# A change to a kernel

A Trainium2 kernel in Tile. Each change is traced through the code before it is run; then its result is given, and at the end why.

## The inputs

From the reference program:

~~~python
kernel_name = 'mk_prb_d4_jaxref_r8_f3f353'
~~~

The reference program's inputs, by name, type and shape:

~~~text
L0_attn_x: float32 [4, 256, 512]
L0_attn_wq: float32 [512, 512]
L0_attn_wk: float32 [512, 512]
L0_attn_wv: float32 [512, 512]
L0_attn_wo: float32 [512, 512]
L0_ffn_gate_qweight: int32 [64, 1376]
L0_ffn_gate_scales: float16 [4, 1376]
L0_ffn_gate_zeros: int32 [4, 172]
L0_ffn_up_qweight: int32 [64, 1376]
L0_ffn_up_scales: float16 [4, 1376]
L0_ffn_up_zeros: int32 [4, 172]
L0_ffn_down_qweight: int32 [172, 512]
L0_ffn_down_scales: float16 [11, 512]
L0_ffn_down_zeros: int32 [11, 64]
L1_attn_bv_q: float32 [4, 128]
L1_attn_bv_k: float32 [4, 128]
L1_attn_bv_v: float32 [4, 128]
L1_ffn_W: float32 [512, 512]
L1_ffn_b: float32 [512]
L1_ffn_A: float32 [64, 512]
L1_ffn_B: float32 [512, 64]
L1_ffn_gate_w: float32 [4, 512]
L1_ffn_gate_b: float32 [4]
L2_attn_Wqkv: float32 [6144, 512]
L2_attn_Wo: float32 [512, 4096]
L2_ffn_W_base: float32 [512, 512]
L2_ffn_b_base: float32 [512]
L2_ffn_A_w: float32 [16, 512]
L2_ffn_B_w: float32 [512, 16]
L2_ffn_router_w: float32 [8, 512]
L2_ffn_cores: float32 [8, 16, 16]
L3_attn_Wq: float32 [4096, 512]
L3_attn_bq: float32 [4096]
L3_attn_Wk: float32 [1024, 512]
L3_attn_bk: float32 [1024]
L3_attn_Wv: float32 [1024, 512]
L3_attn_bv: float32 [1024]
L3_attn_Wo: float32 [512, 4096]
L3_attn_M: float32 [8, 128, 128]
L3_attn_z: float32 [8, 128]
L3_ffn_weight_packed: int32 [131072]
L3_ffn_scale: float32 [512, 1]
L3_ffn_zero_point: float32 [512, 1]
L3_ffn_bias: float32 [512]
~~~

## The kernel

This version passes the check below. Parts that the changes do not touch are left out, as marked.

~~~python
from contextlib import ExitStack, contextmanager
import numpy as np
import concourse.bass as bass
import concourse.tile as tile
from concourse import mybir
from concourse.masks import make_identity, make_causal_mask
from concourse._compat import with_exitstack
F32 = mybir.dt.float32
F16 = mybir.dt.float16
I32 = mybir.dt.int32
F32R = mybir.dt.float32r
AF = mybir.ActivationFunctionType
ALU = mybir.AluOpType
AX = mybir.AxisListType
PSUM = bass.MemoryType.PSUM
P = 128
B, T, C = 4, 256, 512
NT = B * T // P
NC = C // P
NEG = -1e30
# ... lines 21 to 30 stand in the diff
RANK, EXPERTS = 16, 8
L3_HEADS, L3_G = 8, 4
ME = P + 1
@with_exitstack
def block_stack(ctx: ExitStack, tc: tile.TileContext, d: dict, out: bass.AP):
    nc = tc.nc
    const = ctx.enter_context(tc.tile_pool(name="const", bufs=1))
    small = ctx.enter_context(tc.tile_pool(name="small", bufs=4))
    lnp = ctx.enter_context(tc.tile_pool(name="lnp", bufs=2))
    banks = {}
    @contextmanager
    def psum_banks(name, **tags):
        with tc.tile_pool(name=name, bufs=1, space=PSUM) as pool:
            banks.update(pool=pool, tags=tags)
            yield
    def ps(tag, shape, name):
        return banks["pool"].tile(shape, F32, tag=tag, name=name, bufs=banks["tags"][tag])
    def bc(ap, axis, n):
        v = ap.unsqueeze(axis)
        shape = list(v.shape)
        shape[axis] = n
        return v.to_broadcast(shape)
    def add_bias(name, pool):
        row = pool.tile([P, C], F32, name=name + "_row")
        nc.gpsimd.dma_start(out=row, in_=bc(d[name], 0, P))
        for t in range(NT):
            nc.gpsimd.tensor_tensor(x_sb[:, t, :], x_sb[:, t, :], row, ALU.add)
    def load(pool, name, dtype=F32, eng=None):
        src = d[name]
        t = pool.tile(list(src.shape), dtype, tag=name, name=name + "_sb")
        (eng or nc.sync).dma_start(out=t, in_=src)
        return t
    def evac(i, dst, src):
        if i % 2:
            nc.scalar.copy(dst, src)
        else:
            nc.vector.tensor_copy(dst, src)
    def halves(pool, src, shape, name):
        hi = pool.tile(shape, F32R, tag="hi", name=name + "_hi")
        lo = pool.tile(shape, F32R, tag="lo", name=name + "_lo")
        nc.scalar.copy(hi, src)
        nc.vector.tensor_tensor(lo, src, hi.bitcast(F32), ALU.subtract)
        return hi, lo
    x_sb = const.tile([P, NT, C], F32, name="x_sb")
    def load_x(t):
        eng = nc.sync if t % 2 == 0 else nc.scalar
        eng.dma_start(out=x_sb[:, t, :], in_=d["x"][t * P : (t + 1) * P, :])
    for t in range(2):
        load_x(t)
    xT = const.tile([P, NC, B * T], F32, name="xT")
# ... lines 81 to 98 left out
    def normed(t, moments, patterns):
        xn = lnp.tile([P, C], F32, tag="xn", name=f"xn_{t}")
        dst, src = xn, x_sb[:, t, :]
        if patterns:
            before, after, sizes = patterns
            dst = xn.rearrange(after, **sizes)
            src = src.rearrange(before, **sizes)
# ... lines 106 to 112 left out
    def norm(patterns=None, keep=None):
# ... lines 114 to 121 left out
    def softmax(smp, s0, s1):
        p0 = smp.tile([P, 2, P], F32, tag="p0", name="p0")
        p1 = smp.tile([P, 2, 2 * P], F32, tag="p1", name="p1")
        nc.vector.tensor_tensor(p0, s0, bc(cmask[:, P : 2 * P], 1, 2), ALU.add)
        nc.vector.tensor_tensor(p1, s1, bc(cmask, 1, 2), ALU.add)
        return normalised(p0, p1)
    def normalised(p0, p1):
        nm = small.tile([P, 4], F32, tag="nm", name="nm")
        sums = small.tile([P, 4], F32, tag="sums", name="sums")
        nc.vector.tensor_reduce(nm[:, 0:2], p0, AX.X, ALU.max, negate=True)
        nc.vector.tensor_reduce(nm[:, 2:4], p1, AX.X, ALU.max, negate=True)
        for i in range(4):
            p = (p0 if i < 2 else p1)[:, i % 2, :]
            nc.scalar.activation(
                p, p, AF.Exp, bias=nm[:, i : i + 1], scale=1.0, accum_out=sums[:, i : i + 1]
            )
        rs = small.tile([P, 4], F32, tag="rs", name="rs")
        nc.vector.reciprocal(rs, sums)
        nc.gpsimd.tensor_tensor(p0, p0, bc(rs[:, 0:2], 2, P), ALU.mult)
        nc.gpsimd.tensor_tensor(p1, p1, bc(rs[:, 2:4], 2, 2 * P), ALU.mult)
        return p0, p1
    def transposed(smp, p0, p1):
        t0 = ps("T", [P, 2, 2 * P], "pT0")
# ... lines 145 to 148 left out
        nc.scalar.copy(q0, t0)
        t1 = ps("T", [P, 2, P], "pT1")
# ... lines 151 to 155 left out
    def layer0_attention(hook, aside):
        with (
            tc.tile_pool(name="a0w", bufs=1) as wp,
            tc.tile_pool(name="a0", bufs=2) as ap,
            tc.tile_pool(name="a0s", bufs=8) as smp,
            psum_banks("ps_a0", A=4, T=2, H=2),
        ):
            wq, wk = (wp.tile([P, NC, C], F32, name=n + "_sb") for n in ("wq", "wk"))
            first, second = slice(0, C // 2), slice(C // 2, C)
            nc.sync.dma_start(out=wq[:, :, first], in_=d["wq"][:, :, first])
            nc.scalar.dma_start(out=wk[:, :, first], in_=d["wk"][:, :, first])
            rope = load(wp, "rope0")
            swap = load(wp, "swap0", eng=nc.scalar)
            eo = load(wp, "eo0", eng=nc.scalar)
            for t in range(2, NT):
                load_x(t)
            nc.sync.dma_start(out=wq[:, :, second], in_=d["wq"][:, :, second])
            nc.scalar.dma_start(out=wk[:, :, second], in_=d["wk"][:, :, second])
            wv, wo = load(wp, "wv"), load(wp, "wo")
            vbuf = []
            for i in range(2):
                v = wp.tile([P, 2, 2, L0_PAIRS, 32], F32, name=f"v0_{i}")
# ... lines 178 to 184 stand in the diff
            mom = moments(range(2, NT))
            halves = [ps("H", [P, 2, T], f"half_{i}") for i in range(2)]
            halves = [x[:, i, :] for x in halves for i in range(2)]
            turns = []
            def hb():
                turns.append(0)
                return halves[len(turns) * 2 % 4 + len(turns) // 2 % 2]
            due = {}
            def at(h, *fs):
                due.setdefault(h, []).extend(fs)
            def turn(h, b):
                for k, t in enumerate((2 * b, 2 * b + 1)):
                    had = {}
                    def half(c0, t=t, had=had):
                        tp = had[c0] = hb().rearrange("p (c i) -> p c i", c=2)
                        for c in range(2):
                            f = slice((c0 + c) * P, (c0 + c + 1) * P)
                            nc.tensor.transpose(tp[:, c, :], had["xn"][:, f], ident)
                    def copy(c0, t=t, had=had):
                        evac(c0 // 2, xT[:, c0 : c0 + 2, t * P : (t + 1) * P], had[c0])
                    at(h, lambda t=t, had=had: had.update(xn=normed(t, mom, patterns)))
                    for c0 in (0, 2):
                        at(h + 2 + 2 * k, lambda c0=c0, f=half: f(c0))
                        at(h + 3 + 2 * k, lambda c0=c0, f=copy: f(c0))
            class Batch:
                def __init__(self, b):
                    self.b, self.cols = b, slice(b * T, (b + 1) * T)
                    self.qT = ap.tile([P, NC, T], F32, tag="qT", name=f"qT_{b}")
                    self.kT = ap.tile([P, NC, 2, T], F32, tag="kT", name=f"kT_{b}")
                    self.oT = ap.tile([P, NC, T], F32, tag="oT", name=f"oT_{b}")
                    self.v = vbuf[b % 2]
                def features(self, h, qk, blk):
                    had = {}
                    name = f"{self.b}_{qk}_{blk}"
                    def product():
                        pq = had["pq"] = hb()
                        for c in range(NC):
                            nc.tensor.matmul(
                                pq,
                                lhsT=(wq, wk)[qk][:, c, blk * P : (blk + 1) * P],
                                rhs=xT[:, c, self.cols],
                                start=c == 0,
                                stop=c == NC - 1,
                            )
                    def rotary():
                        for k, n in ((1, "qs"), (0, "qc")):
                            had[n] = ap.tile([P, T], F32, tag=n, name=n + name, bufs=3)
                            nc.vector.tensor_tensor(had[n], had["pq"], rope[:, 2 * qk + k, :], ALU.mult)
                    def rotate():
                        had["rot"] = hb()
                        nc.tensor.matmul(had["rot"], lhsT=swap, rhs=had["qs"], start=True, stop=True)
                    def add():
                        if qk == 0:
                            dst = self.qT[:, blk, :]
                        else:
                            dst = had["kk"] = ap.tile([P, T], F32, tag="kk", name="kk" + name)
                        nc.vector.tensor_tensor(dst, had["rot"], had["qc"], ALU.add)
                    def split():
                        dst, kk = self.kT[:, blk], had["kk"]
                        nc.scalar.activation(dst[:, 0, :], kk, AF.Copy, scale=eo[:, 0:1])
                        nc.vector.tensor_scalar(dst[:, 1, :], kk, eo[:, 1:2], None, ALU.mult)
# ... lines 246 to 251 left out
                def values(self, h, tt, half):
                    had = {}
                    def product():
                        pv = had["pv"] = hb()
                        t = 2 * self.b + tt
                        for c in range(NC):
                            nc.tensor.matmul(
                                pv,
                                lhsT=xT[:, c, t * P : (t + 1) * P],
                                rhs=wv[:, c, half * (C // 2) : (half + 1) * (C // 2)],
                                start=c == 0,
                                stop=c == NC - 1,
                            )
# ... lines 265 to 271 left out
                def output(self, h, tt, half):
                    had = {}
                    f = slice(half * (C // 2), (half + 1) * (C // 2))
                    def product():
                        po = had["po"] = hb()
                        for c in range(NC):
                            nc.tensor.matmul(
                                po,
                                lhsT=self.oT[:, c, tt * P : (tt + 1) * P],
                                rhs=wo[:, c, f],
                                start=c == 0,
                                stop=c == NC - 1,
                            )
                    def add():
                        xs = x_sb[:, 2 * self.b + tt, f]
                        nc.vector.tensor_tensor(xs, xs, had["po"], ALU.add)
                    at(h, product)
                    at(h + 1, add)
            rows = [slice(32 * i, 32 * i + 32) for i in range(4)]
            class Block:
                def __init__(self, u, blk):
                    self.u, self.blk = u, blk
                    self.p, self.keys = [], []
# ... lines 295 to 297 left out
                    self.s = [ps("A", [P, 2, n], f"s{part}_{self.blk}_{i}") for i in range(4)]
# ... lines 299 to 306 left out
                def masked(self, part, i):
# ... lines 308 to 313 left out
                                smp.tile([P, 2, 2], F32, tag="sums", name="sums"),
# ... lines 315 to 317 left out
                    p1, p0, nm, _, _ = self.p[i]
                    for e in range(2):
                        nc.vector.tensor_tensor_reduce(
# ... lines 321 to 323 left out
                            scale=-1.0,
# ... lines 325 to 329 left out
                def exponentials(self, e, i):
                    p1, p0, nm, sums, _ = self.p[i]
                    for part, p in ((1, p1), (0, p0)):
                        nc.scalar.activation(
# ... lines 334 to 337 left out
                            scale=-1.0,
                            accum_out=sums[:, e, part : part + 1],
                        )
                def normalise(self, e, i):
                    p1, p0, _, sums, rs = self.p[i]
# ... lines 343 to 350 left out
                def transpose(self, e, i):
                    p1, p0 = self.p[i][:2]
                    tp = ps("T", [P, 3, P], "pT")
                    for k, src in enumerate((p0[:, e, :], p1[:, e, 0:P], p1[:, e, P:T])):
                        nc.tensor.transpose(tp[:, k, :], src, ident)
                    self.turned = tp
                def copied(self, e, i):
                    self.keys.append(smp.tile([P, 3, P], F32, tag="keys", name="keys"))
# ... lines 359 to 372 left out
                def gathered(self, e, av):
                    dst = self.u.oT[:, self.blk, :]
# ... lines 375 to 391 left out
            for h in range(-20, -4):
                for f in due.pop(h, ()):
                    f()
            blocks = []
            E = mybir.EngineType
            with tc.manual_schedule(engines={E.PE, E.DVE, E.Activation, E.Pool}):
                def start(part, n):
                    if part:
                        blocks.append(Block(batches[n // NC], n % NC))
                    blocks[n].scores(part)
                for part in (1, 0):
                    start(part, 0)
                    for i in range(4):
                        blocks[0].masked(part, i)
                for h in range(end + 20):
                    n, s = divmod(h, 8)
                    b, k = divmod(h, span)
                    if k == 2 and b + 1 < B:
                        turn(h, b + 1)
                        batches.append(Batch(b + 1))
# ... lines 412 to 419 left out
                    if k == 17 and 1 <= b < B or h == end:
                        for i in range(4):
                            batches[b - 1].output(h + (2 if h < end else 1) * i, i // 2, i % 2)
                    part = int(s < 4)
                    if s % 4 == 0 and n + 1 < N:
                        start(part, n + 1)
                    if s % 4 == 0 and 8 <= h < len(heads) + 8:
                        m, e, _ = heads[h - 8]
                        av = blocks[m].values(e)
                        at(h + 1, lambda m=m, e=e, av=av: blocks[m].gathered(e, av))
                    if h < len(heads):
                        blocks[n].exponentials(*heads[h][1:])
                    if 1 <= h <= len(heads):
                        m, e, i = heads[h - 1]
                        blocks[m].normalise(e, i)
                    if n + 1 < N:
                        blocks[n + 1].masked(part, s % 4)
                    if 4 <= h < len(heads) + 4:
                        m, e, i = heads[h - 4]
                        blocks[m].copied(e, i)
                    if 3 <= h < len(heads) + 3:
                        m, e, i = heads[h - 3]
# ... lines 442 to 448 stand in the diff
        q = pool.tile(shape, I32, tag="nib", name=name)
        nc.vector.tensor_scalar(
# ... lines 451 to 586 stand in the diff
                        rhs=wd[:, k, :],
# ... lines 588 to 596 stand in the diff
        nc.vector.tensor_scalar(hard, hard, 2.0, -1.0, ALU.mult, ALU.add)
        nc.vector.tensor_tensor(hard, hard, mean.to_broadcast(shape), ALU.mult)
        nc.vector.tensor_tensor(hard, hard, w, ALU.subtract)
        nc.vector.tensor_tensor(hard, hard, w, ALU.add)
        return hard
    def layer1(w):
        with (
            tc.tile_pool(name="l1", bufs=1) as lp,
            tc.tile_pool(name="l1s", bufs=2) as sp,
            psum_banks("ps_l1s", A=2, V=2, M=2, T=2),
        ):
            H = L1_HEADS
            full = lp.tile([P, P], F32, name="full")
            nc.gpsimd.memset(full, 1.0)
            mag = lp.tile([P, 2, H], F32, name="mag")
            nc.scalar.activation(mag, w["bqk"], AF.Abs)
            pm = ps("M", [P, 2, H], "alpha")
            nc.tensor.matmul(pm, lhsT=full, rhs=mag, start=True, stop=True)
            alpha = lp.tile([P, 2, H], F32, name="alpha_qk")
            nc.vector.tensor_scalar(alpha, pm, 1.0 / P, None, ALU.mult)
            qk = signs(lp, w["bqk"], alpha, [P, 2, H], "qk")
            bind = lp.tile([P, H], F32, name="bind")
            nc.vector.tensor_tensor(bind, qk[:, 0, :], qk[:, 1, :], ALU.mult)
            alpha_v = lp.tile([P, H, 1], F32, name="alpha_v")
            nc.vector.tensor_reduce(
                alpha_v[:, :, 0], w["bv"], AX.X, ALU.add, apply_absolute_value=True
            )
            nc.vector.tensor_scalar(alpha_v, alpha_v, 1.0 / P, None, ALU.mult)
            vbind = signs(lp, w["bv"], alpha_v, [P, H, P], "v")
            vbind = vbind.rearrange("p h d -> p (h d)")
            val = lp.tile([P, NT, C], F32, name="val")
            norm(
                keep=lambda t, xn: nc.gpsimd.tensor_tensor(val[:, t, :], xn, vbind, ALU.mult),
            )
            qry = lp.tile([P, H, B * T], F32, name="qry")
            for half in range(2):
                cols = slice(half * 512, half * 512 + 512)
                for h in range(H):
                    nc.vector.tensor_scalar(
                        qry[:, h, cols], xT[:, h, cols], bind[:, h : h + 1], None, ALU.mult
                    )
            lowT = lp.tile([MAX_R + 1, B * T], F32, name="lowT")
            nc.gpsimd.memset(lowT[MAX_R : MAX_R + 1, :], 1.0)
            for g in range(NT // 4):
                n = MAX_R + 4
                pr = ps("M", [P, 4, n], f"rank_{g}")
                for i in range(4):
                    t = 4 * g + i
                    for c in range(NC):
                        nc.tensor.matmul(
                            pr[:, i, :],
                            lhsT=xT[:, c, t * P : (t + 1) * P],
                            rhs=w["rank"][:, c, :],
                            start=c == 0,
                            stop=c == NC - 1,
# ... lines 652 to 671 left out
                tp = ps("T", [MAX_R, 4, P], f"lowT_{g}")
# ... lines 673 to 679 left out
                s0 = ps("A", [P, 2, 2 * P], f"l1s0_{b}_{hp}")
                s1 = ps("A", [P, 2, P], f"l1s1_{b}_{hp}")
# ... lines 682 to 713 left out
            def outputs(b, att):
                for tt in range(2):
                    t = 2 * b + tt
                    cols = slice(t * P, (t + 1) * P)
                    po = ps("V", [P, C], f"l1o_{t}")
                    for c in range(NC):
                        nc.tensor.matmul(
                            po, lhsT=xT[:, c, cols], rhs=w["w1"][:, c, :], start=c == 0, stop=False
# ... lines 722 to 750 left out
    def layer2(w):
        with (
            tc.tile_pool(name="l2", bufs=1) as lp,
            tc.tile_pool(name="l2w", bufs=2) as wp,
            tc.tile_pool(name="l2a", bufs=3) as ap,
            tc.tile_pool(name="l2s", bufs=3) as smp,
            psum_banks("ps_l2s", A=2, V=2, M=2, T=2),
        ):
# ... lines 759 to 769 left out
            pr = ps("M", [P, NT, n], "route")
# ... lines 771 to 788 left out
            for g in range(NT // 4):
                tp = ps("T", [P, 4, P], f"zT_{g}")
# ... lines 791 to 797 left out
                nc.scalar.activation(
# ... lines 799 to 801 left out
                    scale=32.0 / 16.0,
                )
            pc = ps("M", [P, C], "core_out")
# ... lines 805 to 807 left out
            def project(g, b):
                wqkv, _ = ahead[g]
                cols = slice(b * T, (b + 1) * T)
                qT = ap.tile([P, L2_QH, T], F32, tag="q2", name=f"q2_{g}_{b}")
                kv = ap.tile([P, 2, T], F32, tag="kv2", name=f"kv2_{g}_{b}", bufs=2)
                def rotate(dst, src, tab):
                    shape = list(src.shape)
# ... lines 815 to 822 left out
                    pq = ps("M", [P, 2, T], f"pq2_{g}_{b}_{hp}")
# ... lines 824 to 834 left out
                pk = ps("M", [P, 2, T], f"pkv2_{g}_{b}")
# ... lines 836 to 857 left out
            def scores(u, hp):
                qT, kv, _ = u
                s0 = ps("A", [P, 2, P], "l2s0")
                s1 = ps("A", [P, 2, 2 * P], "l2s1")
# ... lines 862 to 872 left out
            def values(g, b, u, hp, p):
                _, kv, oT = u
                q0, q1 = transposed(smp, *p)
                av = ps("V", [P, 2, T], "av2")
# ... lines 877 to 883 left out
                _, wo = ahead[g]
                for tt in range(2):
                    t = 2 * b + tt
                    cols = slice(t * P, (t + 1) * P)
                    po = ps("M", [P, C], f"po2_{g}_{t}")
                    if g == 0:
                        for c in range(NC):
                            nc.tensor.matmul(
                                po, lhsT=xT[:, c, cols], rhs=w["w2"][:, c, :], start=c == 0, stop=False
# ... lines 893 to 915 left out
    def layer3_weights(pool):
# ... lines 917 to 919 left out
        for h in range(L3_HEADS):
            raw = pool.tile([P, L3_G, C], F32, tag="raw", name=f"raw_{h}")
# ... lines 922 to 928 left out
    def layer3(w):
        with (
            tc.tile_pool(name="l3", bufs=1) as lp,
            tc.tile_pool(name="l3s", bufs=2) as sp,
            psum_banks("ps_l3s", A=2, V=2, M=2, T=2),
        ):
            scale = lp.tile([P, C], F32, name="scale3")
# ... lines 936 to 952 left out
            for t in range(NT):
                hi, lo = halves(sp, xT[:, :, t * P : (t + 1) * P], [P, NC, P], f"x3_{t}")
                po = ps("V", [P, C], f"w3_{t}")
# ... lines 956 to 968 left out
            for half in range(2):
                cols = slice(half * 512, half * 512 + 512)
                sig = sp.tile([P, L3_HEADS, 512], F32, tag="sig", name=f"sig_{half}")
                for h in range(L3_HEADS):
                    pq = ps("M", [P, 512], f"q3_{half}_{h}")
# ... lines 974 to 981 left out
                    q = sp.tile([P, 512], F32, tag="q3", name=f"qb_{half}_{h}")
                    e = sp.tile([P, 512], F32, tag="e3", name=f"e_{half}_{h}")
# ... lines 984 to 986 left out
                    nc.vector.scalar_tensor_tensor(sig[:, h, :], q, 0.0, e, ALU.max, ALU.add)
                for i in range(4):
                    t = 4 * half + i
                    at = slice(i * P, (i + 1) * P)
                    ret = sp.tile([P, L3_HEADS, P], F32, tag="ret", name=f"ret_{t}")
                    for h0 in range(0, L3_HEADS, 3):
                        n = min(3, L3_HEADS - h0)
                        pn = ps("A", [P, n, ME], f"num_{t}_{h0}")
                        for k in range(n):
                            nc.tensor.matmul(
                                pn[:, k, :],
                                lhsT=sig[:, h0 + k, at],
# ... lines 999 to 1002 left out
                        den = small.tile([P, n], F32, tag="den", name=f"den_{t}_{h0}")
                        nc.vector.tensor_scalar(den, pn[:, :, P], 1e-6, None, ALU.add)
                        nc.vector.reciprocal(den, den)
                        nc.vector.tensor_tensor(
                            ret[:, h0 : h0 + n, :], pn[:, :, 0:P], bc(den, 2, P), ALU.mult
                        )
                    retT = sp.tile([P, L3_HEADS, P], F32, tag="retT", name=f"retT_{t}")
                    for g in range(2):
                        tp = ps("T", [P, 4, P], f"retT_{t}_{g}")
# ... lines 1012 to 1014 left out
                    po = ps("V", [P, C], f"o3_{t}")
                    for h in range(L3_HEADS):
                        nc.tensor.matmul(
                            po,
# ... lines 1019 to 1022 left out
                        )
                    nc.vector.tensor_tensor(x_sb[:, t, :], x_sb[:, t, :], po, ALU.add)
                    store(t)
    def store(t):
        nc.sync.dma_start(out=out[t * P : (t + 1) * P, :], in_=x_sb[:, t, :])
    def layer1_weights(pool):
        w = {n: load(pool, n) for n in ("w1", "rank", "bqk")}
        w["b1"] = pool.tile([MAX_R + 1, C], F32, name="b1")
        nc.sync.dma_start(out=w["b1"][0:MAX_R, :], in_=d["b1_rank"])
        nc.sync.dma_start(out=w["b1"][MAX_R : MAX_R + 1, :], in_=d["b1_bias"])
        w["gate_b"] = pool.tile([P, 4], F32, name="gate_b")
        nc.gpsimd.dma_start(out=w["gate_b"], in_=bc(d["gate_b"], 0, P))
        w["bv"] = pool.tile([P, L1_HEADS, P], F32, name="bv")
        nc.gpsimd.dma_start(out=w["bv"], in_=bc(d["bv"], 0, P))
# ... lines 1037 to 1055 stand in the diff
            layer1(w1)
        w_last = layer3_weights(w3p)
        layer2(w2)
        layer3(w_last)
def _rope(n, half):
    inv = (1.0 / 10000.0 ** (np.arange(half, dtype=np.float32) / np.float32(half))).astype(np.float32)
    ang = np.outer(inv, np.arange(n, dtype=np.float32)).astype(np.float32)
    return np.cos(ang), np.sin(ang)
def _constants():
    c, s = _rope(T, 8)
    c, s = np.tile(c, (16, 1)), np.tile(s, (16, 1))
    rope0 = np.stack([0.25 * c, 0.25 * s, c, s], 1).astype(np.float32)
    swap0 = np.zeros((P, P), np.float32)
    for m in range(P):
        if m % 16 < 8:
            swap0[m + 8, m] = -1.0
        else:
            swap0[m - 8, m] = 1.0
    even = (np.arange(P) % 32 < 16).astype(np.float32)
    c, s = _rope(T, 64)
    c, s = np.tile(c, (2, 1)), np.concatenate([s, -s])
    k = np.float32(1.0) / np.sqrt(np.float32(P))
    return {
# ... lines 1079 to 1084 stand in the diff
    if order is not None:
# ... lines 1086 to 1109 stand in the diff
    a["rank"] = _chunked(np.concatenate([i["L1_ffn_A"], i["L1_ffn_gate_w"]]).T)
    a["b1_rank"] = i["L1_ffn_B"].T
    a["b1_bias"] = i["L1_ffn_b"][None]
    a["gate_b"] = i["L1_ffn_gate_b"]
    a["bqk"] = np.stack([i["L1_attn_bv_q"].T, i["L1_attn_bv_k"].T], 1)
    a["bv"] = i["L1_attn_bv_v"]
    wqkv = i["L2_attn_Wqkv"].T
    nq, nkv = L2_GROUPS * L2_QH * P, L2_GROUPS * P
    parts = [
        wqkv[:, :nq].reshape(C, L2_GROUPS, -1),
        wqkv[:, nq : nq + nkv].reshape(C, L2_GROUPS, -1),
        wqkv[:, nq + nkv :].reshape(C, L2_GROUPS, -1),
    ]
    wqkv = np.concatenate(parts, -1).reshape(NC, P, L2_GROUPS, 6 * P)
    a["wqkv"] = wqkv.transpose(2, 1, 0, 3)
    a["wo2"] = i["L2_attn_Wo"].T.reshape(L2_GROUPS, L2_QH, P, C).transpose(0, 2, 1, 3)
    a["w2"] = _chunked(i["L2_ffn_W_base"].T)
    a["ar"] = _chunked(np.concatenate([i["L2_ffn_A_w"], i["L2_ffn_router_w"]]).T)
    a["cores"] = i["L2_ffn_cores"].reshape(EXPERTS * RANK, RANK).T
    a["bw"] = i["L2_ffn_B_w"].T
    a["b2"] = i["L2_ffn_b_base"]
    m, k, q = np.meshgrid(np.arange(2), np.arange(2), np.arange(P), indexing="ij")
    order3 = (2 * P * m + 2 * q + k).reshape(NC, P)
    wq3 = i["L3_attn_Wq"].reshape(L3_HEADS, L3_G, P, C)[:, 0].reshape(L3_HEADS * P, C)
    a["wq3"] = _chunked(wq3.T, order3)
    a["bq3"] = i["L3_attn_bq"].reshape(L3_HEADS, L3_G, P)[:, 0].T
    a["wo3"] = i["L3_attn_Wo"].T.reshape(L3_HEADS, L3_G, P, C).transpose(0, 2, 1, 3)
    a["mz"] = np.concatenate([i["L3_attn_M"], i["L3_attn_z"][:, :, None]], -1).transpose(1, 0, 2)
    a["pk3"] = _chunked(i["L3_ffn_weight_packed"].reshape(C, C // 2).T)
# ... lines 1139 to 1141 left out
    return {k: np.ascontiguousarray(v) for k, v in a.items()}
def kernel(**inputs):
    import concourse.bacc as bacc
    from concourse.bass_utils import run_bass_kernel_spmd
    arrays = _arrays({k: np.asarray(v) for k, v in inputs.items()})
    nc = bacc.Bacc("TRN2", target_bir_lowering=False, num_devices=1)
    d = {
        k: nc.dram_tensor(f"in_{k}", v.shape, mybir.dt.from_np(v.dtype), kind="ExternalInput").ap()
        for k, v in arrays.items()
    }
    out = nc.dram_tensor("out_x", (B * T, C), F32, kind="ExternalOutput").ap()
# ... lines 1153 to 1155 left out
    return r.results[0]["out_x"].reshape(B, T, C)
~~~

## The check

Each version is built for the chip and then run in the instruction-level simulator with its race detector on. The run must end, and the outputs must be finite and agree with the reference within bounds. A version can fail by a data race, a semaphore race, a deadlock, NaN or inf, wrong values, a read of memory that it has not written, or a refusal by the build. The simulator fills memory that was never written with NaN and refuses most reads of bytes that still belong to an earlier tile. Tile gives a tile its slot at its first write; tiles of one tag take their slots in the order in which the code first writes them, while other ready work may be reordered; a deadlock over slots is found when the kernel is built. The race detector takes semaphore waits and drains, with what follows from them, as order. Queue order serves between TensorE's matmuls and transposes, except in the row-tile case below; on another engine it does not order a compute instruction's write after an earlier compute instruction's read, whatever the distance. It also counts as data races, when nothing orders them, two engines on one PSUM bank and 32-partition quadrant, reads included; two matmuls from different row tiles of one tiling mode into one bank and quadrant; and two Pool instructions in which different Q7 cores both read or both write the same 16 partitions, the cores being counted from each operand's start partition. A wait on an engine's compute instruction covers its earlier compute instructions. Most reads of SBUF or PSUM bytes last written under another tensor's name are refused, padding included.

## Change 1, to the kernel above

~~~diff
--- before.py
+++ after.py
@@ -21,10 +21,9 @@
 LOOKAHEAD = 2
 L0_PAIRS = 16
 INTER, PACK = 1376, 8
-ROWS = INTER // PACK
-TAIL = ROWS - P
-SLICE = 3 * P
-NBLK = 12
+NBLK = 11
+ROWS = NBLK * P // PACK
+READY = 8
 L1_HEADS = 4
 MAX_R = 64
 L2_GROUPS, L2_QH = 8, 4
@@ -178,7 +177,7 @@
                 nc.gpsimd.memset(v, 0.0)
                 vbuf.append(v)
             hook()
-            patterns = ("p (r h j) -> p j h r", "p (j h r) -> p j h r", dict(j=4, h=2))
+            patterns = ("p (c r j) -> p c j r", "p (c j r) -> p c j r", dict(c=4, j=8))
             mom = moments((0, 1))
             for t in range(2):
                 turned(t, normed(t, mom, patterns))
@@ -442,7 +441,7 @@
                         blocks[m].transpose(e, i)
                     for f in due.pop(h, ()):
                         f()
-                    if h % 4 == 3 and aside:
+                    if h % 2 and aside:
                         aside.pop(0)()
                 assert not due and not aside
     def nibbles(pool, src, shift, shape, name):
@@ -451,136 +450,163 @@
             q, src, shift, 15, ALU.logical_shift_right, ALU.bitwise_and
         )
         return q
-    def zero_points(dst, z, s):
-        nc.vector.scalar_tensor_tensor(dst, z, 1.0, s, ALU.add, ALU.mult)
-    def dequantize(pool, dst, q, s, zp, shape, name):
-        t = pool.tile(shape, F32, tag="deq", name=name)
-        nc.vector.tensor_tensor(t, q, s, ALU.mult)
-        nc.gpsimd.tensor_tensor(dst, t, zp, ALU.subtract)
     class GateUp:
-        def __init__(self, pool, slices):
-            self.pool, self.slices = pool, (slices,)
-            self.raw, self.built = {}, {}
+        def __init__(self, pool, raw, ready, dram):
+            self.pool, self.raw, self.ready = pool, raw, ready
+            self.built = {}
+            self.z = dram.tile([2, 4, NBLK, P], F16, name="gu_z1")
+            self.down_zp = dram.tile([NBLK, C], F32, name="down_zp")
         def load(self):
-            for m in ("gate", "up"):
-                s = self.pool.tile([P, 4, SLICE], F16, tag=m + "s", name=m + "_s", bufs=1)
-                z = self.pool.tile([P, P + 64], I32, tag=m + "z", name=m + "_z", bufs=1)
-                q = self.pool.tile([P, 4, SLICE], I32, tag=m + "q", name=m + "_q", bufs=1)
-                for h in range(2):
-                    half = slice(64 * h, 64 * h + 64)
-                    nc.sync.dma_start(out=q[half], in_=d[m + "_q"])
-                    nc.gpsimd.dma_start(out=s[half], in_=bc(d[m + "_s"], 1, 16))
-                    nc.gpsimd.dma_start(out=z[half], in_=bc(d[m + "_z"], 1, 16))
-                top = q[64:128]
-                nc.vector.tensor_scalar(top, top, 16, None, ALU.logical_shift_right)
-                self.raw[m] = q, s, z
-        def pieces(self, jj):
-            steps, ws = [], []
-            def one(m):
-                q, s, z = self.raw[m]
-                t = {}
-                def zeros(h):
-                    if h == 0:
-                        t["zi"] = self.pool.tile([P, SLICE], I32, tag="zi", name=f"{m}_zi_{jj}", bufs=1)
-                    for at, n, src in ((P * h, P, 0), (2 * P + 64 * h, 64, P)):
-                        nc.vector.tensor_scalar(
-                            t["zi"][:, at : at + n],
-                            z[:, src : src + n],
-                            4 * (jj + 4 * h),
-                            15,
-                            ALU.logical_shift_right,
-                            ALU.bitwise_and,
-                        )
-                def points():
-                    t["zp"] = self.pool.tile([P, SLICE], F32, tag="zp", name=f"{m}_zp_{jj}", bufs=1)
-                    zero_points(t["zp"], t["zi"], s[:, jj, :])
-                    w = self.slices[(jj - 1) % len(self.slices)]
-                    ws.append(w.tile([P, 4, SLICE], F32, tag=m, name=f"{m}_w_{jj}"))
-                def chunk(w, c):
-                    qq = nibbles(self.pool, q[:, jj, :], 4 * c, [P, SLICE], f"{m}_n_{jj}_{c}")
-                    dequantize(
-                        self.pool, w[:, c, :], qq, s[:, jj, :], t["zp"], [P, SLICE], f"{m}_t_{jj}_{c}"
-                    )
-                steps.extend(lambda h=h: zeros(h) for h in range(2))
-                steps.append(points)
-                steps.extend(lambda c=c: chunk(ws[-1], c) for c in range(4))
-            for m in ("gate", "up"):
-                one(m)
-            self.built[jj] = ws
-            return steps
-        def build(self, jj):
-            for f in self.pieces(jj):
-                f()
-            return self.built[jj]
-    def down_weights(pool, tmp):
-        wd = pool.tile([P, NBLK, C], F32, name="wd")
-        for part in range(2):
-            q = tmp.tile([P, C], I32, tag="dq", name=f"dq_{part}", bufs=1)
-            s = tmp.tile([P, C], F16, tag="ds", name=f"ds_{part}", bufs=1)
-            z = tmp.tile([P, C // PACK], I32, tag="dz", name=f"dz_{part}", bufs=1)
-            if part == 0:
-                nc.sync.dma_start(out=q, in_=d["down_q"][0:P, :])
-                nc.gpsimd.dma_start(out=s, in_=bc(d["down_s"][0:8, :], 1, 16))
-                nc.gpsimd.dma_start(out=z, in_=bc(d["down_z"][0:8, :], 1, 16))
-            else:
-                for t in (q, s, z):
-                    nc.gpsimd.memset(t, 0)
-                for h in range(2):
-                    at = 64 * h
-                    nc.sync.dma_start(out=q[at : at + TAIL], in_=d["down_q"][P:ROWS, :])
-                    for t, n in ((s, "down_s"), (z, "down_z")):
-                        nc.gpsimd.dma_start(out=t[at : at + 32], in_=bc(d[n][8:10, :], 1, 16))
-                        nc.gpsimd.dma_start(
-                            out=t[at + 32 : at + TAIL], in_=bc(d[n][10:11, :], 1, TAIL - 32)
-                        )
-                top = q[64:128]
-                nc.vector.tensor_scalar(top, top, 16, None, ALU.logical_shift_right)
-            zi = tmp.tile([P, C // PACK, PACK], I32, tag="dzi", name=f"dzi_{part}", bufs=1)
-            for j in range(PACK):
-                nc.vector.tensor_scalar(
-                    zi[:, :, j], z, 4 * j, 15, ALU.logical_shift_right, ALU.bitwise_and
-                )
-            zp = tmp.tile([P, C], F32, tag="dzp", name=f"dzp_{part}", bufs=1)
-            zero_points(zp, zi.rearrange("p r j -> p (r j)"), s)
-            for j in range(8 if part == 0 else 4):
-                qq = nibbles(tmp, q, 4 * j, [P, C], f"dn_{part}_{j}")
-                dequantize(tmp, wd[:, 8 * part + j, :], qq, s, zp, [P, C], f"dt_{part}_{j}")
-        return wd
-    def layer0_ffn(gu):
+            self.shift = load(self.pool, "shift", I32)
+            self.s16 = load(self.pool, "gu_s", F16)
+            self.zw = load(self.pool, "gu_z", I32)
+            self.dzw = load(self.pool, "down_z", I32)
+            ds = self.raw.tile([P, 4, P], F16, tag="z", name="ds_rows")
+            self.ds = ds[0:NBLK].rearrange("p c i -> p (c i)")
+            nc.sync.dma_start(out=self.ds, in_=d["down_s"])
+            self.s = self.pool.tile([P, 2, NBLK, 4], F32, name="gu_s32")
+        def points(self):
+            n = 2 * 4 * NBLK
+            zi = self.pool.tile([n, 8, 16], I32, name="gu_zi")
+            dzi, zp = (self.raw.tile([P, 4, P], I32, tag="q", name=k) for k in ("d_zi", "d_zp"))
+            dzi, zp = (x[0:NBLK].rearrange("p c i -> p (c i)") for x in (dzi, zp.bitcast(F32)))
+            dz3 = dzi.rearrange("p (r j) -> p r j", j=PACK)
+            def nibble(j):
+                for dst, src in ((zi[:, j, :], self.zw), (dz3[:, :, j], self.dzw)):
+                    nc.vector.tensor_scalar(
+                        dst, src, 4 * j, 15, ALU.logical_shift_right, ALU.bitwise_and
+                    )
+            def finish():
+                nc.vector.tensor_copy(self.s, self.s16)
+                z1 = self.pool.tile([n, P], F16, name="gu_z16")
+                nc.vector.tensor_scalar(z1, zi.rearrange("p j r -> p (j r)"), 1.0, None, ALU.add)
+                nc.sync.dma_start(out=self.z.rearrange("m c b i -> (m c b) i"), in_=z1)
+                nc.vector.scalar_tensor_tensor(zp, dzi, 1.0, self.ds, ALU.add, ALU.mult)
+                nc.sync.dma_start(out=self.down_zp, in_=zp)
+            return [lambda j=j: nibble(j) for j in range(8)] + [finish]
+        def pieces(self, blk):
+            steps = []
+            self.built[blk] = ws = []
+            for m, name in enumerate(("gate", "up")):
+                had = {}
+                def fetch(m=m, name=name, had=had):
+                    q = had["q"] = self.raw.tile([P, 4, P], I32, tag="q", name=f"{name}_q_{blk}")
+                    nc.sync.dma_start(out=q, in_=bc(d[name + "_q"][:, blk], 0, 8))
+                    z = had["z"] = self.raw.tile([P, 4, P], F16, tag="z", name=f"{name}_z_{blk}")
+                    nc.sync.dma_start(out=z, in_=bc(self.z[m, :, blk], 0, P))
+                def nibble(had=had):
+                    nc.vector.tensor_scalar(
+                        had["q"], had["q"], self.shift, 15, ALU.logical_shift_right, ALU.bitwise_and
+                    )
+                def whole(name=name, had=had):
+                    w = self.ready.tile([P, 4, P], F32R, tag=name, name=f"{name}_w_{blk}")
+                    nc.vector.tensor_tensor(w, had["q"], had["z"], ALU.subtract)
+                    ws.append(w)
+                steps.append([fetch, nibble, whole])
+            (fg, ng, wg), (fu, nu, wu) = steps
+            return [lambda: (fg(), fu()), ng, wg, nu, wu]
+    def layer0_ffn(gu, w1_load):
+        E = mybir.EngineType
         with (
             tc.tile_pool(name="f0", bufs=1) as fp,
             tc.tile_pool(name="f0d", bufs=2) as tmp,
-            tc.tile_pool(name="f0s", bufs=1) as slices,
-            psum_banks("ps_f0", A=2, V=2, M=2, T=2),
         ):
-            gu.slices = slices, gu.slices[0]
             hT = fp.tile([P, NBLK, B * T], F32, name="hT")
-            wd = None
-            for jj in range(4):
-                wg, wu = gu.built.get(jj) or gu.build(jj)
-                if jj == 1:
-                    wd = down_weights(fp, tmp)
-                for half in range(2):
+            wd = fp.tile([P, NBLK, C], F32, name="wd")
+            def down_weights(m):
+                q = tmp.tile([P, C], I32, tag="dq", name=f"dq_{m}")
+                nc.sync.dma_start(out=q, in_=bc(d["down_q"][:, m], 0, 8))
+                s = tmp.tile([P, C], F16, tag="ds", name=f"ds_{m}")
+                nc.sync.dma_start(out=s, in_=bc(d["down_s"][m], 0, P))
+                zp = tmp.tile([P, C], F32, tag="dzp", name=f"dzp_{m}")
+                nc.sync.dma_start(out=zp, in_=bc(gu.down_zp[m], 0, P))
+                nc.vector.tensor_scalar(
+                    q, q, gu.shift, 15, ALU.logical_shift_right, ALU.bitwise_and
+                )
+                w = wd[:, m, :]
+                nc.vector.tensor_tensor(w, q, s, ALU.mult)
+                nc.gpsimd.tensor_tensor(w, w, zp, ALU.subtract)
+            with (
+                tc.tile_pool(name="f0x", bufs=1) as xp,
+                psum_banks("ps_f0", F=8),
+                tc.manual_schedule(engines={E.PE, E.DVE, E.Activation, E.Pool}),
+            ):
+                hi, lo = (xp.tile([P, NC, B * T], F32R, name=n) for n in ("x_hi", "x_lo"))
+                def split(half, c):
                     cols = slice(half * 512, half * 512 + 512)
-                    for i, blk in enumerate((jj, jj + 4, 8 + jj)):
-                        pg = ps("A", [P, 512], f"pg_{jj}_{half}_{i}")
-                        pu = ps("V", [P, 512], f"pu_{jj}_{half}_{i}")
-                        for w, dst in ((wg, pg), (wu, pu)):
-                            for c in range(NC):
+                    nc.scalar.copy(hi[:, c, cols], xT[:, c, cols])
+                    nc.vector.tensor_tensor(
+                        lo[:, c, cols], xT[:, c, cols], hi[:, c, cols].bitcast(F32), ALU.subtract
+                    )
+                class Sum:
+                    def __init__(self, blk, half, m):
+                        self.s = [gu.s[:, m, blk, g : g + 1] for g in range(4)]
+                        cols = slice(half * 512, half * 512 + 512)
+                        self.parts = []
+                        w = gu.built[blk][m]
+                        for g in range(4):
+                            p = ps("F", [P, 512], f"gu_{m}_{blk}_{half}_{g}")
+                            for k, x in enumerate((hi, lo)):
                                 nc.tensor.matmul(
-                                    dst,
-                                    lhsT=w[:, c, i * P : (i + 1) * P],
-                                    rhs=xT[:, c, cols],
-                                    start=c == 0,
-                                    stop=c == NC - 1,
+                                    p, lhsT=w[:, g, :], rhs=x[:, g, cols], start=k == 0, stop=k == 1
                                 )
-                        sg = tmp.tile([P, 512], F32, tag="sg", name=f"sg_{jj}_{half}_{i}")
-                        nc.scalar.activation(sg, pg, AF.Sigmoid)
-                        nc.vector.tensor_tensor(sg, sg, pg, ALU.mult)
-                        nc.vector.tensor_tensor(hT[:, blk, cols], sg, pu, ALU.mult)
-            for t in range(NT):
-                po = ps("M", [P, C], f"dn_{t}")
-                for k in range(NBLK):
+                            self.parts.append(p)
+                    def scaled(self):
+                        self.a = xp.tile([P, 512], F32, tag="sa", name="sa", bufs=5)
+                        self.b = xp.tile([P, 512], F32, tag="sb", name="sb", bufs=2)
+                        for g, t in enumerate((self.a, self.b)):
+                            nc.scalar.activation(t, self.parts[g], AF.Copy, scale=self.s[g])
+                        for g, t in enumerate((self.a, self.b), 2):
+                            nc.vector.scalar_tensor_tensor(
+                                t, self.parts[g], self.s[g], t, ALU.mult, ALU.add
+                            )
+                    def added(self):
+                        nc.gpsimd.tensor_tensor(self.a, self.a, self.b, ALU.add)
+                class Gated:
+                    def __init__(self, blk, half, g, u):
+                        self.dst = hT[:, blk, half * 512 : half * 512 + 512]
+                        self.g, self.u = g, u
+                    def sigmoid(self):
+                        self.sg = xp.tile([P, 512], F32, tag="sg", name="sg", bufs=2)
+                        nc.scalar.activation(self.sg, self.g.a, AF.Sigmoid)
+                    def product(self):
+                        nc.gpsimd.tensor_tensor(self.sg, self.sg, self.g.a, ALU.mult)
+                    def store(self):
+                        nc.vector.tensor_tensor(self.dst, self.sg, self.u.a, ALU.mult)
+                for c in range(NC):
+                    split(0, c)
+                todo = []
+                for blk in range(READY, NBLK):
+                    todo.extend(gu.pieces(blk))
+                subs = [(blk, half, m) for blk in range(NBLK) for half in range(2) for m in range(2)]
+                sums, gated = [], []
+                for u in range(len(subs) + 6):
+                    if u < len(subs):
+                        blk, half, m = subs[u]
+                        sums.append(Sum(blk, half, m))
+                        sums[u].scaled()
+                        if u < 4:
+                            split(1, u)
+                    if 1 <= u <= len(subs):
+                        sums[u - 1].added()
+                    if u % 2 and 3 <= u < len(subs) + 2:
+                        blk, half, _ = subs[u - 3]
+                        gated.append(Gated(blk, half, sums[u - 3], sums[u - 2]))
+                        gated[-1].sigmoid()
+                        gated[-1].product()
+                    if u % 2 == 0 and gated and u // 2 - 2 < len(gated):
+                        gated[u // 2 - 2].store()
+                    if u >= 4 and todo:
+                        todo.pop(0)()
+                    if u in (len(subs) - 6, len(subs) - 3):
+                        down_weights((u - len(subs)) // 3 + 2)
+            with psum_banks("ps_f1", D=8):
+                w1_load()
+                def output(t, po):
+                    o16 = tmp.tile([P, C], F16, tag="o16", name=f"o16_{t}")
+                    nc.scalar.copy(o16, po)
+                    nc.vector.tensor_tensor(x_sb[:, t, :], x_sb[:, t, :], o16, ALU.add)
+                def product(t, po, k):
                     nc.tensor.matmul(
                         po,
                         lhsT=hT[:, k, t * P : (t + 1) * P],
@@ -588,9 +614,19 @@
                         start=k == 0,
                         stop=k == NBLK - 1,
                     )
-                o16 = tmp.tile([P, C], F16, tag="o16", name=f"o16_{t}")
-                nc.scalar.copy(o16, po)
-                nc.vector.tensor_tensor(x_sb[:, t, :], x_sb[:, t, :], o16, ALU.add)
+                first = [ps("D", [P, C], f"dn_{t}") for t in range(4)]
+                for k in range(NBLK):
+                    if k >= 2:
+                        down_weights(k)
+                    for t in range(4):
+                        product(t, first[t], k)
+                for t in range(4):
+                    output(t, first[t])
+                for t in range(4, NT):
+                    po = ps("D", [P, C], f"dn_{t}")
+                    for k in range(NBLK):
+                        product(t, po, k)
+                    output(t, po)
     def signs(pool, w, mean, shape, name):
         hard = pool.tile(shape, F32, tag=name, name=name + "_hard")
         nc.vector.tensor_scalar(hard, w, 0.0, None, ALU.is_ge)
@@ -1037,19 +1073,26 @@
         return w
     def layer2_weights(pool):
         return {n: load(pool, n) for n in ("w2", "ar", "cores", "bw")}
+    early = ExitStack()
+    w1 = {}
     with (
-        tc.tile_pool(name="gu", bufs=2) as gup,
-        tc.tile_pool(name="gus", bufs=1) as gus,
+        tc.tile_pool(name="gu", bufs=1) as gup,
+        tc.tile_pool(name="gur", bufs=2) as raw,
+        tc.tile_pool(name="gus", bufs=READY) as ready,
+        tc.tile_pool(name="dram", bufs=1, space=bass.MemoryType.DRAM) as dram,
     ):
-        gu = GateUp(gup, gus)
+        gu = GateUp(gup, raw, ready, dram)
         aside = []
         def hook():
             gu.load()
-            aside.extend(gu.pieces(0))
+            aside.extend(gu.points())
+            for blk in range(READY):
+                aside.extend(gu.pieces(blk))
+        def w1_load():
+            pool = early.enter_context(tc.tile_pool(name="w1", bufs=1, side="right"))
+            w1.update(layer1_weights(pool))
         layer0_attention(hook, aside)
-        early = ExitStack()
-        w1 = layer1_weights(early.enter_context(tc.tile_pool(name="w1", bufs=1, side="right")))
-        layer0_ffn(gu)
+        layer0_ffn(gu, w1_load)
     with tc.tile_pool(name="w3", bufs=1) as w3p:
         w2 = layer2_weights(w3p)
         with early:
@@ -1079,6 +1122,7 @@
         "rope2": np.stack([k * c, k * s, c, s], 1).astype(np.float32),
         "rope0": rope0,
         "swap0": swap0,
+        "shift": 4 * (np.arange(P, dtype=np.int32)[:, None] // 16),
         "eo0": np.stack([even, 1 - even], 1),
     }
 def _chunked(w, order=None):
@@ -1086,24 +1130,28 @@
         w = w[order.reshape(-1)]
     return w.reshape(-1, P, w.shape[1]).transpose(1, 0, 2)
 def _arrays(i):
-    j, h, r = np.meshgrid(np.arange(4), np.arange(2), np.arange(64), indexing="ij")
-    order0 = (8 * r + 4 * h + j).reshape(4, P)
+    c, j, r = np.meshgrid(np.arange(4), np.arange(8), np.arange(16), indexing="ij")
+    order0 = (P * c + 8 * r + j).reshape(4, P)
     a = dict(_constants())
     a["x"] = i["L0_attn_x"].reshape(B * T, C)
     for n in ("wq", "wk", "wv"):
         a[n] = _chunked(i["L0_attn_" + n].T, order0)
     a["wo"] = _chunked(i["L0_attn_wo"].T)
-    def sliced(w):
-        w = w.reshape(-1, ROWS, 2, 4).transpose(0, 3, 2, 1)
-        pad = np.zeros((*w.shape[:3], 64 - TAIL), w.dtype)
-        tail = np.concatenate([w[..., P:], pad], -1)
-        return np.concatenate([w[:, :, 0, :P], w[:, :, 1, :P], tail[:, :, 0], tail[:, :, 1]], -1)
+    def padded(w, axis, n):
+        shape = list(w.shape)
+        shape[axis] = n - shape[axis]
+        return np.concatenate([w, np.zeros(shape, w.dtype)], axis)
+    scales, zeros = [], []
     for m in ("gate", "up"):
-        a[m + "_q"] = sliced(i[f"L0_ffn_{m}_qweight"])
-        a[m + "_s"] = sliced(i[f"L0_ffn_{m}_scales"])
-        z = i[f"L0_ffn_{m}_zeros"]
-        a[m + "_z"] = np.concatenate([z, np.zeros((len(z), 64 - TAIL), z.dtype)], 1)
-    a["down_q"] = i["L0_ffn_down_qweight"]
+        q = padded(i[f"L0_ffn_{m}_qweight"], 1, NBLK * P).reshape(4, 16, NBLK, 16, 8)
+        a[m + "_q"] = q.transpose(1, 2, 0, 4, 3).reshape(16, NBLK, 4, P)
+        s = padded(i[f"L0_ffn_{m}_scales"], 1, NBLK * P).reshape(4, NBLK, 16, 8)
+        scales.append(s.transpose(3, 2, 1, 0).reshape(P, NBLK, 4))
+        zeros.append(padded(i[f"L0_ffn_{m}_zeros"], 1, ROWS).reshape(4 * NBLK, 16))
+    a["gu_s"] = np.stack(scales, 1)
+    a["gu_z"] = np.concatenate(zeros)
+    q = padded(i["L0_ffn_down_qweight"], 0, ROWS).reshape(NBLK, 16, C)
+    a["down_q"] = q.transpose(1, 0, 2)
     a["down_s"] = i["L0_ffn_down_scales"]
     a["down_z"] = i["L0_ffn_down_zeros"]
     a["w1"] = _chunked(i["L1_ffn_W"].T)
~~~

### Trace

1. Hunks in order.
- Constants: `NBLK` 12 to 11, `ROWS` = 11*128/8 = 176, new `READY = 8`.
- Attention: `patterns` becomes `(c r j)` to `(c j r)`; `aside` is popped at every odd `h`.
- `GateUp` is rewritten: pools `gup`, `raw` (tags q, z, two slots each), `ready` (tags gate, up, eight slots each), and DRAM tiles `z` and `down_zp`.
- `layer0_ffn` is rewritten: `hT`, `wd`, `hi`/`lo` in F32R, PSUM tag F=8 then D=8, classes `Sum` and `Gated`, a manual schedule, `down_weights(m)`.
- The down product splits into four interleaved token tiles and then four serial ones.
- Driver: new pools, `w1_load` called inside the FFN, `early` created sooner.
- Host: `shift`, `order0`, and packed or padded weights, scales and zeros.

2. Does the permutation agree everywhere? The source feature 128c+8r+j goes to chunk c, partition 16j+r. `order0 = (P * c + 8 * r + j)` has shape (4,8,16), giving the same order to wq, wk and wv. For gate, `reshape(4, 16, NBLK, 16, 8)` makes the packed row 16c+r; DMA partition 16j+r takes row r, and `shift` = 4*(p//16) = 4j picks nibble j, hence feature 128c+8r+j. The output column is 16jj+rr for original feature 128b+8rr+jj. Down row 16m+r, nibble j, is 128m+8r+j at partition 16j+r, so `hT` agrees.

3. Scales: `transpose(3, 2, 1, 0)` places 8rr+jj at partition 16jj+rr, with [P,2,11,4] after the stack. Zeros: row m*44+c*11+b, and `zi[:, j, :]` flattened as (j r) gives column 16jj+rr; DRAM `m c b i` has the same row order. Padding gives q=0, z=1 and weight -1, but scale 0, so the sum is 0 and `hT` is 0 there; the padded down weight is a finite -zp times 0. The values close.

4. Is the new shift operand legal? `self.shift` is a [P,1] int32 pointer scalar in a bitwise instruction. The Trainium skill's page on DVE scalar operands and raw-bit mode says a 4-byte pointer scalar reaches the lane as raw bits, and logical shifts are exact on the 32-bit lane. In `w = q - z` the integers stay within -16..14, exact in fp32.

5. Slots of `raw` and the count of `aside`. `points()` gives 9 steps and eight blocks give 40, so 49. `heads` covers 16 blocks times 8 = 128 turns, with 64 odd ones, so `assert not due and not aside` holds for `aside`. Tag q is first written in the order d_zi (nibble 0), d_zp (`finish`), gate_q_0, up_q_0; `finish` ends the first two before the fetch. Tag z: ds_rows, gate_z_0, up_z_0; ds is last read in `finish`. No cycle follows.

6. Space in the attention phase. Old `gu` pools: 19968 raw + 3072 for zi/zp + 6144 for nib/deq + 12288 slices = 41472 bytes. New: `gup` 32+192+64+256+352+512+256 = 1664, `raw` 6144, `ready` 2*8*2048 = 32768, together 40576. It shrinks, so this phase fits as before.

7. Space in the FFN phase: 40576 + `hT` 45056 + `wd` 22528 + `tmp` 12288 + `f0x` (32768+10240+4096+4096 = 51200) = 171648 bytes, beside `x_sb` and `xT` at 32768 and `lnp` at 4096 at least. That is 208512 of about 212992, leaving 4480 for ident, mask and small tiles. Their lines are partly left out, so the exact total cannot be formed. The passing attention phase beside the same constants holds 41472 + weights 53760 + `ap` 40960 + keys 12288, plus p0/p1 tiles whose lines are left out. If those are eight-deep at [P,2,P] and [P,2,T], about 24576 more, it reaches 173056, above 171648. The fit is plausible, not proved.

8. PSUM and rotating slots in the sum loop. Each `Sum` takes four F banks, so trip u reuses those of u-2, which `scaled` of u-2 has read. `sa` with five slots: index 5 reuses index 0, last read by `gated[0].store()` at u=4, before `scaled` at u=5. Middle: index 25 reuses 20, stored at u=24. Last: gated 21 is made at u=45 and stored at u=46; at u=48 index 22 is not below 22. `sb` and `sg` turn over in two. Each sum part has its own bank, so no `start` clears a neighbour's bits.

9. `ready` slots: block 8's gate weight is written at u=6, and block 0's gate is last read at u=2. Block 10's last piece is at u=18, its use at u=40. `down_weights` at u=38 gives -2+2 = 0, and at u=41 gives -1+2 = 1. These close.

10. Who writes `hi` and `lo` before each `Sum`? Before the loop, `for c in range(NC): split(0, c)` writes columns 0:512 of all four chunks. Columns 512:1024 come only from `if u < 4: split(1, u)`, placed after `sums.append(Sum(blk, half, m))`. The list runs `for blk ... for half in range(2) for m in range(2)`:
- u=0: (0,0,0), reads half 0; then `split(1, 0)`.
- u=1: (0,0,1), reads half 0; then `split(1, 1)`.
- u=2: (0,1,0), reads half 1 of chunks g=0,1,2,3; only chunks 0 and 1 are written.
- u=3: (0,1,1), reads half 1 of all; chunk 3 is still unwritten.

11. Could anything supply chunk 2 at u=2? The matmul is `rhs=x[:, g, cols]` with cols 512:1024 and g=2, on `hi`. The only writers of `hi` and `lo` are the two lines in `split`, and `split(1, 2)` is traced after that matmul. Dependencies follow traced accesses, so the later write is ordered behind the read; the manual schedule keeps the written order on PE, ACT and DVE. `xp` is newly opened and no memset touches `hi`. The bytes are either never written or left by tiles of the closed attention pools.

12. Remaining places: D=8 covers eight output tiles, each `hT` block is stored by u=46, and `wd` slice k is built before its product. `w1_load` comes after `f0x` closes, so its right-side pool, roughly 13.5 KiB, does not meet those 51200 bytes.

13. Weighing: the matmul at u=2, g=2 reads half 1 of `hi` before `split(1, 2)` writes it, certain on every schedule. It outranks the unproved space sum. The forecast is a refused read of unwritten or stale SBUF bytes, with NaN in the output as the next reading of the same fault.

Verdict before the run: it reads memory that it has not written, or goes out of bounds (chance of passing: 4 in 100).

### Result

The version read memory that it had not written, or went out of bounds.

~~~text
RuntimeError: Attempt to read data for sbuf tensor x_hi_3485 (id: 640) accessed memory that's potentially conflicting with
  - qc3_1_2_2703 (line 230, id: 530)
  - qc3_0_3_2931 (line 230, id: 565)
  - qc3_1_3_2987 (line 230, id: 574)
~~~

## Trying a fix

Steps 10 and 11 found it: `x_hi` is read at u=2 before `split(1, 2)`. The 2048-byte half-row plausibly spans the three 1024-byte `qc` slots named, `qc3_1_2`, `qc3_0_3` and `qc3_1_3`. All four second-half splits must precede u=2; the first two trips can carry them.

~~~diff
--- before.py
+++ after.py
@@ -586,6 +586,7 @@
                         sums.append(Sum(blk, half, m))
                         sums[u].scaled()
-                        if u < 4:
-                            split(1, u)
+                        if u < 2:
+                            for c in (2 * u, 2 * u + 1):
+                                split(1, c)
                     if 1 <= u <= len(subs):
                         sums[u - 1].added()
~~~

Trips 0 and 1 now write chunks 0 to 3 of the second half in `hi` and `lo`, ahead of the first matmuls that read them. They add no tile or space, and PE waits only on work that follows its own trips 0 and 1, so no cycle appears. The build already placed every pool. What remains is a fault hidden later, in the blocks after READY, the down weights or the values. Chance of passing: 85 in 100.

The patched version passed the check.

The pass confirms that writing all second-half chunks in trips 0 and 1 cures the fault; the patched version was not run on a chip. It does not confirm which bytes of `x_hi` overlapped the named slots, which the cause rightly calls plausible. The patch gives up the even spread of one split per trip over four trips. Calling `split(1, c)` for every chunk before the loop would also serve.

## Why change 1 failed

The deciding rule is the check's: most reads of bytes that still belong to an earlier tile are refused, this matmul's among them. Before the change the gate and up products read `rhs=xT[:, c, cols]` directly, so no split copy had to be filled first. On a chip (not run) nothing would make the matmul wait for a write that comes after it in the code, and block 0's second-half gate and up sums would take stale bytes.

The trace in hindsight. The trace's forecast was right, by the true cause. Step 10 decided it by running u=0 to 3 against `split(1, u)`. Step 11 left open "never written or left by tiles"; the message settles it as earlier tiles. Step 7's "The fit is plausible, not proved" is settled too, since the build finished and the simulator ran. The pass of the patched version bears out that nothing further was hidden behind the refused read.

Two counts slip. Step 7's "weights 53760" omits `eo0`, which takes a padded 32 bytes: 32768+4096+512+32+16384 = 53792. Step 12's "roughly 13.5 KiB" is 8192+1088+32+2048+32+2048 = 13440 bytes, about 13.1 KiB. Step 8 names the wrong last reads: `store` reads `self.u.a`, so `sa` index 0 is last read by `gated[0].product()` at u=3, and index 20 by `gated[10].product()` at u=23. The odd indices are the ones that `store` reads: index 1 is read at u=4, before index 6 reuses its slot at u=6. None of these slips changes a finding. Step 5's 128 turns rest on left-out lines for `heads`, and step 7's p0/p1 sizes are a guess.

To carry over. When a producer is spread over the trips of a loop that also consumes it, list for each early trip every chunk the consumer reads and every chunk written before it in code order; the first trip that switches to a new half must find every chunk that it reads already written.
